# A change to a kernel

A Trainium2 kernel in Tile for eight cores. Each change is traced through the code before it is run; then its result is given, and at the end why.

## The inputs

From the reference program:

~~~python
kernel_name = 'mk_xattn_ffn_d1_seqx_r4_da4cec'
~~~

The reference program's inputs, by name, type and shape, before any split over the cores:

~~~text
x: bfloat16 [16, 100, 256]
ctx_1024: bfloat16 [16, 361, 256]
L0_xattn_Wq: bfloat16 [256, 256]
L0_xattn_bq: bfloat16 [256]
L0_xattn_Wk: bfloat16 [256, 256]
L0_xattn_bk: bfloat16 [256]
L0_xattn_Wv: bfloat16 [256, 256]
L0_xattn_bv: bfloat16 [256]
L0_xattn_Wo: bfloat16 [256, 256]
L0_xattn_bo: bfloat16 [256]
L0_ffn_gate_w: bfloat16 [32, 256]
L0_ffn_gate_bias: bfloat16 [32]
L0_ffn_w_gate: bfloat16 [32, 128, 256]
L0_ffn_w_up: bfloat16 [32, 128, 256]
L0_ffn_w_down: bfloat16 [32, 256, 128]
L0_ffn_sh_gate: bfloat16 [256, 256]
L0_ffn_sh_up: bfloat16 [256, 256]
L0_ffn_sh_down: bfloat16 [256, 256]
~~~

## The kernel

This version passes the check below.

~~~python
import concourse.bass as bass
import concourse.tile as tile
from concourse import mybir
from concourse.libnrt import get_dma_mask_from_physical, logical_to_physical_core_id
F32 = mybir.dt.float32
BF = mybir.dt.bfloat16
FH = mybir.dt.float16
ACT = mybir.ActivationFunctionType
ALU = mybir.AluOpType
AX = mybir.AxisListType
ALL = [list(range(8))]
ENG = mybir.EngineType
NEG = -1e30
T = 100
NE = 4
def input_shard_spec():
    eight = ("core_a", "core_b", "hbm")
    return {
        "x": (eight, None, None),
        "ctx_1024": (eight, None, None),
        "L0_ffn_w_gate": (eight, None, None),
        "L0_ffn_w_up": (eight, None, None),
        "L0_ffn_w_down": (eight, None, None),
    }
def kernel(tc, ins, outs):
    nc = tc.nc
    out = outs[0]
    V, S, G, PE, SP = nc.vector, nc.scalar, nc.gpsimd, nc.tensor, nc.sync
    with tc.tile_pool(name="cst", bufs=1) as cst, \
            tc.tile_pool(name="wk", bufs=2) as wk, \
            tc.tile_pool(name="ex", bufs=9) as exp_, \
            tc.tile_pool(name="psA", bufs=4, space=bass.MemoryType.PSUM) as psA, \
            tc.tile_pool(name="psB", bufs=2, space=bass.MemoryType.PSUM) as psB, \
            tc.tile_pool(name="psY", bufs=2, space=bass.MemoryType.PSUM) as psY, \
            tc.manual_schedule(engines={ENG.PE, ENG.DVE, ENG.Activation, ENG.Pool, ENG.SP}):
        def bank(pool, dt=F32):
            return pool.tile([128, 512 if dt == F32 else 1024], dt, name="bank")
        steps = []
        def at(t, fn, *args):
            steps.append((t, len(steps), fn, args))
        def load(eng, name, shape, src):
            t = cst.tile(shape, BF, name=name)
            eng.dma_start(out=t[:], in_=src)
            return t
        W = {n: ins["L0_" + n] for n in ("xattn_Wq", "xattn_Wk", "xattn_Wv", "xattn_Wo", "xattn_bq", "xattn_bk",
                                         "xattn_bv", "xattn_bo", "ffn_gate_w", "ffn_gate_bias", "ffn_w_gate",
                                         "ffn_w_up", "ffn_w_down", "ffn_sh_gate", "ffn_sh_up", "ffn_sh_down")}
        bqk = cst.tile([128, 2, 2], BF, name="bqk")
        xt = load(SP, "xt", [T, 2, 256], ins["x"][:, :, :].rearrange("b t d -> t b d"))
        cx = load(S, "cx", [T, 2, 256], ins["ctx_1024"][:, 0:T, :].rearrange("b t d -> t b d"))
        wkk = load(SP, "wkk", [128, 2, 256], W["xattn_Wk"][:, :].rearrange("(c p) n -> p c n", p=128))
        S.dma_start(out=bqk[:, :, 1], in_=W["xattn_bk"][:].rearrange("(c p) -> p c", p=128))
        wq = load(SP, "wq", [128, 2, 256], W["xattn_Wq"][:, :].rearrange("(c p) n -> p c n", p=128))
        S.dma_start(out=bqk[:, :, 0], in_=W["xattn_bq"][:].rearrange("(c p) -> p c", p=128))
        wng = load(SP, "wng", [128, NE, 256], W["ffn_w_gate"][:, :, :].rearrange("e i h -> i e h"))
        wnu = load(SP, "wnu", [128, NE, 256], W["ffn_w_up"][:, :, :].rearrange("e i h -> i e h"))
        wnd = load(SP, "wnd", [128, NE, 2, 128], W["ffn_w_down"][:, :, :].rearrange("e (p c) i -> p e c i", c=2))
        wv = load(SP, "wv", [128, 2, 256], W["xattn_Wv"][:, :].rearrange("(c p) n -> p c n", p=128))
        bvb = load(SP, "bvb", [T, 256], W["xattn_bv"][:].unsqueeze(0).to_broadcast([T, 256]))
        wo = load(SP, "wo", [128, 2, 256], W["xattn_Wo"][:, :].rearrange("(c p) n -> p c n", p=128))
        bob = load(SP, "bob", [T, 256], W["xattn_bo"][:].unsqueeze(0).to_broadcast([T, 256]))
        gwn = load(SP, "gwn", [32, 256], W["ffn_gate_w"][:, :])
        gbb = load(SP, "gbb", [T, 32], W["ffn_gate_bias"][:].unsqueeze(0).to_broadcast([T, 32]))
        sng = load(SP, "sng", [128, 2, 256], W["ffn_sh_gate"][:, :].rearrange("(s i) h -> i s h", i=128))
        snu = load(SP, "snu", [128, 2, 256], W["ffn_sh_up"][:, :].rearrange("(s i) h -> i s h", i=128))
        snd = load(SP, "snd", [128, 2, 256], W["ffn_sh_down"][:, :].rearrange("(p c) i -> p c i", c=2))
        idf = cst.tile([128, 128], F32, name="idf")
        V.memset(idf[:], 0.0)
        mkq = cst.tile([T, T], BF, name="mkq")
        V.memset(mkq[:], 0.0)
        mkk = cst.tile([T, T], BF, name="mkk")
        V.memset(mkk[:], 0.0)
        half = cst.tile([T, 2], F32, name="half")
        V.memset(half[:], -0.5)
        warm = cst.tile([T, 2], F32, name="warm")
        S.activation(out=warm[:], in_=half[:], func=ACT.Exp)
        G.affine_select(out=idf[:], in_=idf[:], compare_op=ALU.not_equal, fill=1.0, base=0,
                        pattern=[[-1, 128]], channel_multiplier=1)
        G.affine_select(out=mkq[:], in_=mkq[:], compare_op=ALU.is_ge, fill=NEG, base=0,
                        pattern=[[-1, T]], channel_multiplier=1)
        G.affine_select(out=mkk[:], in_=mkk[:], compare_op=ALU.is_ge, fill=NEG, base=0,
                        pattern=[[1, T]], channel_multiplier=-1)
        one = cst.tile([128, 2], F32, name="one")
        V.memset(one[:, 0:1], 0.0)
        V.memset(one[:, 1:2], 1.0)
        for j in range(4):
            V.memset(one[32 * j:32 * j + 16, 0:1], 1.0)
            V.memset(one[32 * j:32 * j + 16, 1:2], 0.0)
        oneq = cst.tile([128, 2], F32, name="oneq")
        V.tensor_scalar(out=oneq[:], in0=one[:], scalar1=0.25, scalar2=None, op0=ALU.mult)
        mst = [cst.tile([T, 2, 272], FH, name=f"mst{b}") for b in range(2)]
        cmb = [cst.tile([T, 128], FH, name=f"cmb{b}") for b in range(2)]
        gsp = [cst.tile([T, 12], F32, name=f"gsp{b}") for b in range(2)]
        tog = [cst.tile([T, 8], F32, name=f"tog{b}") for b in range(2)]
        V.memset(mst[0][:], 0.0)
        idb = cst.tile([128, 128], BF, name="idb")
        V.tensor_copy(out=idb[:], in_=idf[:])
        idh = cst.tile([128, 128], FH, name="idh")
        V.tensor_copy(out=idh[:], in_=idf[:])
        va = cst.tile([T, 2, 16, 17], FH, name="va")
        bkf = cst.tile([128, 2, 2], F32, name="bkf")
        bqp = cst.tile([128, 2, 2], F32, name="bqp")
        def more_constants():
            G.memset(va[:, :, :, 16:17], 1.0)
            G.memset(mst[1][:], 0.0)
            for b in range(2):
                G.memset(cmb[b][:], 0.0)
                G.memset(gsp[b][:], -1e30)
        def biases():
            for p in range(2):
                V.tensor_scalar(out=bkf[:, :, p], in0=bqk[:, :, 1], scalar1=1.0, scalar2=one[:, p:p + 1],
                                op0=ALU.add, op1=ALU.mult)
            V.tensor_scalar(out=bkf[:], in0=bkf[:], scalar1=-1.0, scalar2=None, op0=ALU.add)
            for p in range(2):
                V.tensor_scalar(out=bqp[:, :, p], in0=bqk[:, :, 0], scalar1=oneq[:, p:p + 1], scalar2=None,
                                op0=ALU.mult)
        def normalise(t, dst, src):
            st = wk.tile([T, 6], F32, name="st")
            mv = wk.tile([T, 2], F32, name="mv")
            ve = wk.tile([T, 1], F32, name="ve")
            rs = wk.tile([T, 1], F32, name="rs")
            at(t, lambda: V.bn_stats(out=st[:], in_=src))
            at(t + .40, lambda: V.bn_aggr(out=mv[:], in_=st[:]))
            at(t + .54, lambda: V.tensor_scalar(out=ve[:], in0=mv[:, 1:2], scalar1=1e-5, scalar2=None, op0=ALU.add))
            at(t + .75, lambda: G.tensor_tensor(out=rs[:], in0=ve[:], in1=half[:, 0:1], op=ALU.pow))
            at(t + 1.40, lambda: V.tensor_scalar(out=dst, in0=src, scalar1=mv[:, 0:1], scalar2=rs[:],
                                                 op0=ALU.subtract, op1=ALU.mult))
        xn = cst.tile([T, 2, 256], FH, name="xn")
        xnT = [cst.tile([128, 2, T], FH, name=f"xnT{b}") for b in range(2)]
        qq = [cst.tile([128, 2, 2, T], FH, name=f"qq{b}") for b in range(2)]
        kk = [cst.tile([128, 2, 2, T], FH, name=f"kk{p}") for p in range(2)]
        ctT = cst.tile([128, 2, 200], BF, name="ctT")
        def ctx_transposed():
            ps = bank(psY, BF)
            for c in range(2):
                for b in range(2):
                    PE.transpose(out=ps[:, c * 200 + b * T:c * 200 + (b + 1) * T],
                                 in_=cx[:, b, 128 * c:128 * c + 128], identity=idb[0:T, 0:T])
            S.copy(out=ctT[:].rearrange("p c t -> p (c t)"), in_=ps[:, 0:400])
        def masked(m, dst, src, mul, add):
            if m == 0:
                V.tensor_scalar(out=dst, in0=src, scalar1=mul, scalar2=add, op0=ALU.mult, op1=ALU.add)
            else:
                S.activation(out=dst, in_=src, func=ACT.Identity, scale=mul, bias=add)
        def keys(t, m):
            box = []
            def mm():
                box.append(bank(psY))
                for c in range(2):
                    PE.matmul(box[0][:, 0:200], wkk[:, c, 128 * m:128 * m + 128], ctT[:, c, :],
                              start=c == 0, stop=c == 1)
            def evac(p):
                masked(m, kk[p][:, m].rearrange("p b k -> p (b k)"), box[0][:, 0:200],
                       one[:, p:p + 1], bkf[:, m, p:p + 1])
            at(t, mm)
            for p in range(2):
                at(t + .7 + .4 * p, evac, p)
        def x_transposed(b):
            ps = bank(psB, FH)
            for c in range(2):
                PE.transpose(out=ps[:, T * c:T * c + T], in_=xn[:, b, 128 * c:128 * c + 128],
                             identity=idh[0:T, 0:T])
            V.tensor_copy(out=xnT[b][:].rearrange("p c t -> p (c t)"), in_=ps[:, 0:200])
        def queries(t, b, m, dt=.6):
            box = []
            def mm():
                box.append(bank(psB))
                for c in range(2):
                    PE.matmul(box[0][:, 0:T], wq[:, c, 128 * m:128 * m + 128], xnT[b][:, c, :],
                              start=c == 0, stop=c == 1)
            def evac(p):
                masked(m, qq[b][:, p, m, :], box[0][:, 0:T], oneq[:, p:p + 1], bqp[:, m, p:p + 1])
            at(t, mm)
            for p in range(2):
                at(t + dt + .3 * p, evac, p)
        mine = [cst.tile([128, 768], BF, name=f"mine{k}") for k in range(NE)]
        wall = [cst.tile([128, 8, 768], BF, name=f"wall{k}") for k in range(NE)]
        wsh = cst.tile([128, 2, 768], BF, name="wsh")
        every = [cst.tile([T, 7, 256], BF, name=f"every{b}") for b in range(2)]
        ob = [cst.tile([T, 256], BF, name=f"ob{b}") for b in range(2)]
        def transpose6(t, dst, g, u, d, eng, gap=(0, 0, 0)):
            box = []
            def pair(n, two):
                if not box:
                    box.append(bank(psY, BF))
                for i, src in enumerate(two):
                    PE.transpose(out=box[0][:, 256 * n + 128 * i:256 * n + 128 * i + 128], in_=src, identity=idb[:])
            def copy():
                if eng is S:
                    S.copy(out=dst, in_=box[0][:, 0:768])
                else:
                    V.tensor_copy(out=dst, in_=box[0][:, 0:768])
            at(t + gap[0], pair, 0, (g[:, 0:128], g[:, 128:256]))
            at(t + gap[1], pair, 1, (u[:, 0:128], u[:, 128:256]))
            at(t + gap[2], pair, 2, d)
            at(t + gap[2] + .45, copy)
        def send(k):
            cc.remote_dma_broadcast_einops(wall[k][:], mine[k][:], remote_sem=cc.sems[k], repeat="R p f -> S p R f")
        x1 = cst.tile([T, 2, 256], F32, name="x1")
        h32 = cst.tile([T, 2, 256], F32, name="h32")
        hT = cst.tile([128, 2, 2, T], FH, name="hT")
        hTf = cst.tile([128, 2, 2, T], F32, name="hTf")
        xb = cst.tile([T, 2, 256], F32, name="xb")
        gwT = cst.tile([128, 2, 32], F32, name="gwT")
        cT = [cst.tile([128, T], FH, name=f"cT{b}") for b in range(2)]
        mq4 = mkq[:].unsqueeze(1).to_broadcast([T, 4, T])
        mk4 = mkk[:].unsqueeze(1).to_broadcast([T, 4, T])
        def attend(b, t1, tm1, tmax, t2, tm2, t3):
            ps1 = [None] * 4
            ps2 = [None] * 4
            q2 = wk.tile([128, 2, 2, T], FH, name="q2")
            pt = wk.tile([T, 4, 400], FH, name="pt")
            def view(ps):
                return ps[0:T, 0:400].rearrange("q (p c k) -> q p c k", p=2, c=2)
            def masks(ps, j, m4):
                ps[j] = bank(psA)
                PE.matmul(ps[j][0:T, 0:400].rearrange("q (s k) -> q s k", s=4), idb[0:T, 0:T], m4,
                          start=True, stop=False)
            def scores1(p, c):
                for j in range(4):
                    r = slice(32 * j, 32 * j + 32)
                    PE.matmul(view(ps1[j])[:, p, c, :], qq[b][r, p, c, :], kk[p][r, c, b, :],
                              start=False, stop=p == 1 and c == 1)
            def rowmax(j):
                V.tensor_reduce(
                    out=mst[b][:, :, 0:256].rearrange("q p (c x) -> q p c x", c=2)[:, :, :, 32 * j + 16],
                    in_=view(ps1[j]), axis=AX.X, op=ALU.max)
            def maxT():
                box["pm"] = bank(psB)
                pm = box["pm"]
                for p in range(2):
                    for c in range(2):
                        s = 2 * p + c
                        PE.matmul(pm[:, T * s:T * s + T],
                                  mst[b][:, p, 16 * p + 128 * c:16 * p + 128 * c + 128],
                                  idh[0:T, 0:T], start=True, stop=True)
            def addmax():
                pm = box["pm"]
                V.tensor_tensor(out=q2[:].rearrange("x p c q -> x (p c q)"),
                                in0=qq[b][:].rearrange("x p c q -> x (p c q)"), in1=pm[:, 0:400], op=ALU.add)
            def scores2(p, c):
                for j in range(4):
                    r = slice(32 * j, 32 * j + 32)
                    PE.matmul(view(ps2[j])[:, p, c, :], kk[p][r, c, b, :], q2[r, p, c, :],
                              start=False, stop=p == 1 and c == 1)
            def expo(j):
                S.activation(out=pt[:, j, :], in_=ps2[j][0:T, 0:400], func=ACT.Exp)
            box = {}
            for j in range(4):
                at(tm1[j], masks, ps1, j, mq4)
                at(tmax[j], rowmax, j)
                at(tm2[j], masks, ps2, j, mk4)
                at(t2 + 1.3 + .39 * j, expo, j)
            for p in range(2):
                for c in range(2):
                    at(t1 + .05 * (2 * p + c), scores1, p, c)
                    at(t2 + 1.05 + .05 * (2 * p + c), scores2, p, c)
            at(t2, maxT)
            at(t2 + .5, addmax)
            rz = wk.tile([T, 16], F32, name="rz")
            on = wk.tile([T, 256], FH, name="on")
            oT = wk.tile([128, 2, T], FH, name="oT")
            def values(j):
                if j == 0:
                    box["po"] = bank(psB)
                for p in range(2):
                    for c in range(2):
                        s, h = 2 * p + c, 8 * c + 2 * j + p
                        PE.matmul(box["po"][0:T, 17 * h:17 * h + 17], pt[:, j, T * s:T * s + T], va[:, b, h, :],
                                  start=True, stop=True)
            def norm_o():
                pv = box["po"][0:T, 0:272].rearrange("q (h d) -> q h d", d=17)
                V.reciprocal(out=rz[:], in_=pv[:, :, 16])
                V.tensor_tensor(out=on[:].rearrange("q (h d) -> q h d", d=16), in0=pv[:, :, 0:16],
                                in1=rz[:].unsqueeze(2).to_broadcast([T, 16, 16]), op=ALU.mult)
            def oTs():
                ps = bank(psB, FH)
                for c in range(2):
                    PE.transpose(out=ps[:, T * c:T * c + T], in_=on[:, 128 * c:128 * c + 128],
                                 identity=idh[0:T, 0:T])
                V.tensor_copy(out=oT[:].rearrange("p c t -> p (c t)"), in_=ps[:, 0:200])
            def project_o():
                pw = bank(psB)
                for c in range(2):
                    PE.matmul(pw[0:T, 0:256], oT[:, c, :], wo[:, c, :], start=c == 0, stop=c == 1)
                V.tensor_tensor(out=x1[:, b, :], in0=pw[0:T, 0:256], in1=xb[:, b, :], op=ALU.add)
            def hTs():
                ps = bank(psB)
                for c in range(2):
                    PE.transpose(out=ps[:, T * c:T * c + T], in_=h32[:, b, 128 * c:128 * c + 128],
                                 identity=idf[0:T, 0:T])
                S.copy(out=hT[:, b].rearrange("x c t -> x (c t)"), in_=ps[:, 0:200])
                V.tensor_copy(out=hTf[:, b].rearrange("x c t -> x (c t)"), in_=ps[:, 0:200])
            for j in range(4):
                at(t2 + 1.8 + .39 * j, values, j)
            at(t3, norm_o)
            at(t3 + .75, oTs)
            at(t3 + 1.2, project_o)
            normalise(t3 + 1.9, h32[:, b, :], x1[:, b, :])
            at(t3 + 3.7, hTs)
            route(b, t3 + 4.4)
        def project_v(b):
            G.tensor_tensor(out=xb[:, b, :], in0=xt[:, b, :], in1=bob[:], op=ALU.add)
            ps = bank(psB)
            for c in range(2):
                PE.matmul(ps[0:T, 0:256], ctT[:, c, T * b:T * b + T], wv[:, c, :], start=c == 0, stop=c == 1)
            V.tensor_tensor(out=va[:, b, :, 0:16], in0=ps[0:T, 0:256].rearrange("k (h d) -> k h d", d=16),
                            in1=bvb[:].rearrange("k (h d) -> k h d", d=16), op=ALU.add)
        def gate_transposed():
            ps = bank(psB, BF)
            for c in range(2):
                PE.transpose(out=ps[:, 32 * c:32 * c + 32], in_=gwn[:, 128 * c:128 * c + 128],
                             identity=idb[0:32, 0:32])
            V.tensor_copy(out=gwT[:].rearrange("p c e -> p (c e)"), in_=ps[:, 0:64])
        def route(b, t):
            ex = wk.tile([T, 32], F32, name="ex")
            sc = wk.tile([T, 32], F32, name="sc")
            sb = wk.tile([T, 32], F32, name="sb")
            q4 = sb[:].rearrange("t (g m) -> t g m", m=4)
            hl = wk.tile([T, 2, 8, 2], F32, name="hl")
            m1 = wk.tile([T, 2, 8], F32, name="m1")
            m2 = wk.tile([T, 8], F32, name="m2")
            gm = wk.tile([T, 12], F32, name="gm")
            ma = wk.tile([T, 32], F32, name="ma")
            toe = wk.tile([T, 8], F32, name="toe")
            mr = wk.tile([T, 32], F32, name="mr")
            w = wk.tile([T, 32], F32, name="w")
            wsum = wk.tile([T, 1], F32, name="wsum")
            def logits():
                pl = bank(psB)
                for c in range(2):
                    PE.matmul(pl[0:T, 0:32], hTf[:, b, c, :], gwT[:, c, :], start=c == 0, stop=c == 1)
                S.activation(out=ex[:], in_=pl[0:T, 0:32], func=ACT.Exp, scale=-1.0)
            def transposed():
                ps = bank(psB, FH)
                PE.transpose(out=ps[:, 0:T], in_=cmb[b][:], identity=idh[0:T, 0:T])
                V.tensor_copy(out=cT[b][:], in_=ps[:, 0:T])
            at(t, logits)
            chain = (
                lambda: V.tensor_scalar(out=ex[:], in0=ex[:], scalar1=1.0, scalar2=None, op0=ALU.add),
                lambda: V.reciprocal(out=sc[:], in_=ex[:]),
                lambda: V.tensor_tensor(out=sb[:], in0=sc[:], in1=gbb[:], op=ALU.add),
                lambda: V.tensor_tensor(out=hl[:, 0], in0=q4[:, :, 0:2], in1=q4[:, :, 2:4], op=ALU.max),
                lambda: V.tensor_tensor(out=hl[:, 1], in0=q4[:, :, 0:2], in1=q4[:, :, 2:4], op=ALU.min),
                lambda: V.tensor_tensor(out=m1[:], in0=hl[:, :, :, 0], in1=hl[:, :, :, 1], op=ALU.max),
                lambda: V.tensor_tensor(out=m2[:], in0=hl[:, 0, :, 0], in1=hl[:, 0, :, 1], op=ALU.min),
                lambda: V.tensor_tensor(out=m2[:], in0=m2[:], in1=m1[:, 1], op=ALU.max),
                lambda: V.tensor_tensor(out=gsp[b][:, 0:8], in0=m1[:, 0], in1=m2[:], op=ALU.add),
                lambda: V.max(out=tog[b][:], in_=gsp[b][:, 0:8]),
                lambda: V.memset(tog[b][:, 4:8], -1e30),
                lambda: V.match_replace(out=gm[:], in_to_replace=tog[b][:], in_values=gsp[b][:], imm_value=-2e30),
                lambda: V.scalar_tensor_tensor(out=ma[:].rearrange("t (g m) -> t g m", m=4),
                                               in0=gm[:, 0:8].unsqueeze(2).to_broadcast([T, 8, 4]), scalar=-1e29,
                                               in1=q4, op0=ALU.is_le, op1=ALU.mult),
                lambda: V.max(out=toe[:], in_=ma[:]),
                lambda: V.match_replace(out=mr[:], in_to_replace=toe[:], in_values=ma[:], imm_value=-1e30),
                lambda: V.scalar_tensor_tensor(out=w[:], in0=mr[:], scalar=-1e29, in1=sc[:],
                                               op0=ALU.is_le, op1=ALU.mult, accum_out=wsum[:]),
                lambda: V.tensor_scalar(out=wsum[:], in0=wsum[:], scalar1=1e-20, scalar2=None, op0=ALU.add),
                lambda: V.reciprocal(out=wsum[:], in_=wsum[:]),
                lambda: V.tensor_scalar(out=cmb[b][:, 0:32], in0=w[:], scalar1=wsum[:], scalar2=1.25,
                                        op0=ALU.mult, op1=ALU.mult),
            )
            for i, fn in enumerate(chain):
                at(t + .75 + .22 * i, fn)
            at(t + .8 + .22 * len(chain), transposed)
        yy = [None, None]
        a1s = {}
        def weights(n):
            if n == 0:
                return None, [wsh[:, s, :] for s in range(2)]
            k, m = divmod(n - 1, 2)
            rs = range(4 * m, 4 * m + 4)
            return [4 * r + k for r in rs], [wall[k][:, r, :] for r in rs]
        def up(b, n):
            es, wts = weights(n)
            nt = len(wts) * T
            pg = bank(psA)
            pu = bank(psA)
            th = exp_.tile([128, 400], FH, name="th")
            us = exp_.tile([128, 400], FH, name="us")
            gs = exp_.tile([128, 400], FH, name="gs")
            a1 = exp_.tile([128, 400], FH, name="a1")
            a1s[b, n] = a1
            for o, ps in ((0, pg), (256, pu)):
                for i, w_ in enumerate(wts):
                    for c in range(2):
                        PE.matmul(ps[:, T * i:T * i + T], w_[:, o + 128 * c:o + 128 * c + 128], hT[:, b, c, :],
                                  start=c == 0, stop=c == 1)
            S.activation(out=th[:, 0:nt], in_=pg[:, 0:nt], func=ACT.Tanh, scale=0.5)
            S.mul(out=us[:, 0:nt], in_=pu[:, 0:nt], mul=0.5 if es is None else 1.0)
            V.scalar_tensor_tensor(out=gs[:, 0:nt], in0=th[:, 0:nt], scalar=1.0, in1=pg[:, 0:nt],
                                   op0=ALU.add, op1=ALU.mult)
            V.tensor_tensor(out=a1[:, 0:nt], in0=gs[:, 0:nt], in1=us[:, 0:nt], op=ALU.mult)
        def scale(b, n):
            es, wts = weights(n)
            if es is None:
                return
            pc = bank(psB)
            for i, e in enumerate(es):
                PE.matmul(pc[:, T * i:T * i + T], idh[:, e:e + 1].to_broadcast([128, 128]), cT[b][:],
                          start=True, stop=True)
            cs = exp_.tile([128, 400], FH, name="cs")
            S.copy(out=cs[:], in_=pc[:, 0:400])
            act = exp_.tile([128, 400], FH, name="act")
            (V if b == 1 and n > 5 else G).tensor_tensor(out=act[:], in0=a1s[b, n][:], in1=cs[:], op=ALU.mult)
            a1s[b, n] = act
        def down(b, n):
            es, wts = weights(n)
            if n == 0:
                yy[b] = bank(psY)
            act = a1s[b, n]
            for i, w_ in enumerate(wts):
                for c in range(2):
                    PE.matmul(yy[b][:, T * c:T * c + T], w_[:, 512 + 128 * c:512 + 128 * c + 128],
                              act[:, T * i:T * i + T], start=n == 0 and i == 0 and c == 0,
                              stop=n == 8 and i == 3 and c == 1)
        def finish(b):
            yT = wk.tile([128, 2, T], FH, name="yT")
            V.tensor_copy(out=yT[:].rearrange("p c t -> p (c t)"), in_=yy[b][:, 0:200])
            ps = bank(psB, FH)
            for c in range(2):
                PE.transpose(out=ps[0:T, 128 * c:128 * c + 128], in_=yT[:, c, :], identity=idh[:])
            V.tensor_tensor(out=ob[b][:].rearrange("t (h c) -> t c h", c=2),
                            in0=ps[0:T, 0:256].rearrange("t (c h) -> t c h", c=2),
                            in1=x1[:, b, :].rearrange("t (h c) -> t c h", c=2), op=ALU.add)
        ov = out[:, :, :].rearrange("(r b) t h -> t r b h", r=8)
        def gather(b):
            for arm in tc.SwitchCoreId([mybir.EngineType.Pool, mybir.EngineType.SP], n=128):
                rank = arm.logical % 8
                phys = [logical_to_physical_core_id(arm.logical - rank + r) for r in range(8)]
                mask = [get_dma_mask_from_physical(phys[r], phys[0]) for r in range(8)]
                if rank:
                    cc.remote_dma(every[b][:, rank - 1, :], ob[b][:], remote_sem=cc.sems[NE + b],
                                  pid=phys[0] % 8, routing_id=arm.pa.rid, dma_engine_mask=mask[rank])
                else:
                    SP.dma_start(out=ov[:, 0, b, :], in_=ob[b][:])
                    cc.wait_inc(cc.sems[NE + b], sum(bin(m).count("1") for m in mask[1:]), acquire=[every[b][:]])
                    SP.dma_start(out=ov[:, 1:8, b, :], in_=every[b][:])
        normalise(10.9, xn[:, 0, :], xt[:, 0, :])
        normalise(11.25, xn[:, 1, :], xt[:, 1, :])
        at(11.5, ctx_transposed)
        at(12.1, biases)
        at(12.6, more_constants)
        keys(12.45, 0)
        at(12.7, x_transposed, 0)
        keys(12.9, 1)
        queries(13.4, 0, 0)
        queries(13.5, 0, 1)
        for k in range(NE):
            transpose6((14.05, 15.4, 16.4, 17.3)[k], mine[k][:], wng[:, k, :], wnu[:, k, :],
                       (wnd[:, k, 0, :], wnd[:, k, 1, :]), S, ((0, .25, .8), (0, 0, 0), (0, 0, 0), (0, 0, 0))[k])
            at((15.9, 16.9, 17.6, 18.3)[k], send, k)
        at(17.0, x_transposed, 1)
        queries(17.75, 1, 0, 1.0)
        queries(17.8, 1, 1, .5)
        at(19.0, project_v, 0)
        at(20.9, project_v, 1)
        for s in range(2):
            transpose6(21.4 + .7 * s, wsh[:, s, :], sng[:, s, :], snu[:, s, :],
                       (snd[:, 0, 128 * s:128 * s + 128], snd[:, 1, 128 * s:128 * s + 128]), S)
        at(21.3, gate_transposed)
        attend(0, 15.0, (10.8, 10.9, 11.9, 12.0), (15.3, 15.8, 16.3, 16.8), 17.4, (16.0, 16.5, 17.0, 17.3), 21.0)
        attend(1, 21.0, (19.4, 19.8, 20.2, 20.6), (21.6, 22.1, 23.0, 24.3), 24.8, (22.2, 22.7, 23.6, 24.8), 28.3)
        seq = [(up, 0, 0), (up, 0, 1), (up, 0, 2), (up, 0, 3), (up, 0, 4), (down, 0, 0)]
        for n in range(1, 5):
            seq += [(scale, 0, n), (up, 0, n + 4), (down, 0, n)]
        seq += [(up, 1, 0), (down, 1, 0)]
        for n in range(5, 9):
            seq += [(scale, 0, n), (up, 1, n - 4), (down, 0, n)]
        seq += [(finish, 0), (gather, 0)]
        for n in range(1, 5):
            seq += [(scale, 1, n), (up, 1, n + 4), (down, 1, n)]
        seq += [(scale, 1, 5), (scale, 1, 6)]
        for n in range(5, 9):
            seq += [(down, 1, n)] + ([(scale, 1, n + 2)] if n < 7 else [])
        seq += [(finish, 1), (gather, 1)]
        cost = {up: .82, scale: .2, down: .41, finish: .2, gather: 0}
        t = 26.4
        for fn, *args in seq:
            at(t, fn, *args)
            t += cost[fn]
        with tc.collective(replica_groups=ALL, shared_outs=[w[:] for w in wall + every], sems=NE + 2) as cc:
            for k, (_, _, fn, args) in enumerate(sorted(steps, key=lambda s: s[:2])):
                fn(*args)
                if fn is send and args[0] == NE - 1:
                    for k in range(NE):
                        cc.wait_inc(cc.sems[k], 16, acquire=[wall[k][:]])
~~~

## The check

Each version is built for the chip and then run in the instruction-level simulator with its race detector on. The run must end, and the outputs must be finite and agree with the reference within bounds. A version can fail by a data race, a semaphore race, a deadlock, NaN or inf, wrong values, a read of memory that it has not written, or a refusal by the build. The simulator fills memory that was never written with NaN and refuses most reads of bytes that still belong to an earlier tile. Tile gives a tile its slot at its first write; tiles of one tag take their slots in the order in which the code first writes them, while other ready work may be reordered; a deadlock over slots is found when the kernel is built. The race detector takes semaphore waits and drains, with what follows from them, as order. Queue order serves between TensorE's matmuls and transposes, except in the row-tile case below; on another engine it does not order a compute instruction's write after an earlier compute instruction's read, whatever the distance. It also counts as data races, when nothing orders them, two engines on one PSUM bank and 32-partition quadrant, reads included; two matmuls from different row tiles of one tiling mode into one bank and quadrant; and two Pool instructions in which different Q7 cores both read or both write the same 16 partitions, the cores being counted from each operand's start partition. A wait on an engine's compute instruction covers its earlier compute instructions. Most reads of SBUF or PSUM bytes last written under another tensor's name are refused, padding included.

## Change 1, to the kernel above

~~~diff
--- before.py
+++ after.py
@@ -1,3 +1,4 @@
+import heapq
 import concourse.bass as bass
 import concourse.tile as tile
 from concourse import mybir
@@ -38,6 +39,7 @@
         steps = []
         def at(t, fn, *args):
             steps.append((t, len(steps), fn, args))
+        later = at
         def load(eng, name, shape, src):
             t = cst.tile(shape, BF, name=name)
             eng.dma_start(out=t[:], in_=src)
@@ -137,8 +139,8 @@
                     PE.transpose(out=ps[:, c * 200 + b * T:c * 200 + (b + 1) * T],
                                  in_=cx[:, b, 128 * c:128 * c + 128], identity=idb[0:T, 0:T])
             S.copy(out=ctT[:].rearrange("p c t -> p (c t)"), in_=ps[:, 0:400])
-        def masked(m, dst, src, mul, add):
-            if m == 0:
+        def masked(on_vector, dst, src, mul, add):
+            if on_vector:
                 V.tensor_scalar(out=dst, in0=src, scalar1=mul, scalar2=add, op0=ALU.mult, op1=ALU.add)
             else:
                 S.activation(out=dst, in_=src, func=ACT.Identity, scale=mul, bias=add)
@@ -150,7 +152,7 @@
                     PE.matmul(box[0][:, 0:200], wkk[:, c, 128 * m:128 * m + 128], ctT[:, c, :],
                               start=c == 0, stop=c == 1)
             def evac(p):
-                masked(m, kk[p][:, m].rearrange("p b k -> p (b k)"), box[0][:, 0:200],
+                masked(m == 0, kk[p][:, m].rearrange("p b k -> p (b k)"), box[0][:, 0:200],
                        one[:, p:p + 1], bkf[:, m, p:p + 1])
             at(t, mm)
             for p in range(2):
@@ -169,7 +171,7 @@
                     PE.matmul(box[0][:, 0:T], wq[:, c, 128 * m:128 * m + 128], xnT[b][:, c, :],
                               start=c == 0, stop=c == 1)
             def evac(p):
-                masked(m, qq[b][:, p, m, :], box[0][:, 0:T], oneq[:, p:p + 1], bqp[:, m, p:p + 1])
+                masked(m == 0 or b == 1, qq[b][:, p, m, :], box[0][:, 0:T], oneq[:, p:p + 1], bqp[:, m, p:p + 1])
             at(t, mm)
             for p in range(2):
                 at(t + dt + .3 * p, evac, p)
@@ -250,7 +252,7 @@
                 at(tm1[j], masks, ps1, j, mq4)
                 at(tmax[j], rowmax, j)
                 at(tm2[j], masks, ps2, j, mk4)
-                at(t2 + 1.3 + .39 * j, expo, j)
+                at(t2 + 1.5 + .39 * j, expo, j)
             for p in range(2):
                 for c in range(2):
                     at(t1 + .05 * (2 * p + c), scores1, p, c)
@@ -292,20 +294,25 @@
                 S.copy(out=hT[:, b].rearrange("x c t -> x (c t)"), in_=ps[:, 0:200])
                 V.tensor_copy(out=hTf[:, b].rearrange("x c t -> x (c t)"), in_=ps[:, 0:200])
             for j in range(4):
-                at(t2 + 1.8 + .39 * j, values, j)
+                at(t2 + 2.0 + .39 * j, values, j)
             at(t3, norm_o)
-            at(t3 + .75, oTs)
-            at(t3 + 1.2, project_o)
-            normalise(t3 + 1.9, h32[:, b, :], x1[:, b, :])
-            at(t3 + 3.7, hTs)
-            route(b, t3 + 4.4)
-        def project_v(b):
-            G.tensor_tensor(out=xb[:, b, :], in0=xt[:, b, :], in1=bob[:], op=ALU.add)
-            ps = bank(psB)
-            for c in range(2):
-                PE.matmul(ps[0:T, 0:256], ctT[:, c, T * b:T * b + T], wv[:, c, :], start=c == 0, stop=c == 1)
-            V.tensor_tensor(out=va[:, b, :, 0:16], in0=ps[0:T, 0:256].rearrange("k (h d) -> k h d", d=16),
-                            in1=bvb[:].rearrange("k (h d) -> k h d", d=16), op=ALU.add)
+            at(t3 + .7, oTs)
+            at(t3 + 1.3, project_o)
+            normalise(t3 + 2.25, h32[:, b, :], x1[:, b, :])
+            at(t3 + 4.15, hTs)
+            route(b, t3 + 5.3)
+        def project_v(t, b, t_add):
+            box = []
+            def mm():
+                box.append(bank(psB))
+                for c in range(2):
+                    PE.matmul(box[0][0:T, 0:256], ctT[:, c, T * b:T * b + T], wv[:, c, :], start=c == 0, stop=c == 1)
+            def add():
+                V.tensor_tensor(out=va[:, b, :, 0:16], in0=box[0][0:T, 0:256].rearrange("k (h d) -> k h d", d=16),
+                                in1=bvb[:].rearrange("k (h d) -> k h d", d=16), op=ALU.add)
+                G.tensor_tensor(out=xb[:, b, :], in0=xt[:, b, :], in1=bob[:], op=ALU.add)
+            at(t, mm)
+            at(t_add, add)
         def gate_transposed():
             ps = bank(psB, BF)
             for c in range(2):
@@ -387,11 +394,11 @@
                     for c in range(2):
                         PE.matmul(ps[:, T * i:T * i + T], w_[:, o + 128 * c:o + 128 * c + 128], hT[:, b, c, :],
                                   start=c == 0, stop=c == 1)
-            S.activation(out=th[:, 0:nt], in_=pg[:, 0:nt], func=ACT.Tanh, scale=0.5)
-            S.mul(out=us[:, 0:nt], in_=pu[:, 0:nt], mul=0.5 if es is None else 1.0)
-            V.scalar_tensor_tensor(out=gs[:, 0:nt], in0=th[:, 0:nt], scalar=1.0, in1=pg[:, 0:nt],
-                                   op0=ALU.add, op1=ALU.mult)
-            V.tensor_tensor(out=a1[:, 0:nt], in0=gs[:, 0:nt], in1=us[:, 0:nt], op=ALU.mult)
+            later(.5, lambda: S.activation(out=th[:, 0:nt], in_=pg[:, 0:nt], func=ACT.Tanh, scale=0.5))
+            later(.9, lambda: S.mul(out=us[:, 0:nt], in_=pu[:, 0:nt], mul=0.5 if es is None else 1.0))
+            later(1.0, lambda: V.scalar_tensor_tensor(out=gs[:, 0:nt], in0=th[:, 0:nt], scalar=1.0, in1=pg[:, 0:nt],
+                                                      op0=ALU.add, op1=ALU.mult))
+            later(1.4, lambda: V.tensor_tensor(out=a1[:, 0:nt], in0=gs[:, 0:nt], in1=us[:, 0:nt], op=ALU.mult))
         def scale(b, n):
             es, wts = weights(n)
             if es is None:
@@ -401,10 +408,12 @@
                 PE.matmul(pc[:, T * i:T * i + T], idh[:, e:e + 1].to_broadcast([128, 128]), cT[b][:],
                           start=True, stop=True)
             cs = exp_.tile([128, 400], FH, name="cs")
-            S.copy(out=cs[:], in_=pc[:, 0:400])
             act = exp_.tile([128, 400], FH, name="act")
-            (V if b == 1 and n > 5 else G).tensor_tensor(out=act[:], in0=a1s[b, n][:], in1=cs[:], op=ALU.mult)
+            a1 = a1s[b, n]
             a1s[b, n] = act
+            eng = V if b == 1 and n > 6 else G
+            later(.3, lambda: S.copy(out=cs[:], in_=pc[:, 0:400]))
+            later(.7, lambda: eng.tensor_tensor(out=act[:], in0=a1[:], in1=cs[:], op=ALU.mult))
         def down(b, n):
             es, wts = weights(n)
             if n == 0:
@@ -448,41 +457,52 @@
         queries(13.4, 0, 0)
         queries(13.5, 0, 1)
         for k in range(NE):
-            transpose6((14.05, 15.4, 16.4, 17.3)[k], mine[k][:], wng[:, k, :], wnu[:, k, :],
+            transpose6((14.05, 15.9, 16.9, 18.7)[k], mine[k][:], wng[:, k, :], wnu[:, k, :],
                        (wnd[:, k, 0, :], wnd[:, k, 1, :]), S, ((0, .25, .8), (0, 0, 0), (0, 0, 0), (0, 0, 0))[k])
-            at((15.9, 16.9, 17.6, 18.3)[k], send, k)
-        at(17.0, x_transposed, 1)
-        queries(17.75, 1, 0, 1.0)
-        queries(17.8, 1, 1, .5)
-        at(19.0, project_v, 0)
-        at(20.9, project_v, 1)
+            at((16.4, 17.6, 18.6, 19.6)[k], send, k)
+        project_v(16.5, 0, 18.1)
+        at(19.5, x_transposed, 1)
+        queries(20.0, 1, 0, .3)
+        queries(20.05, 1, 1, .9)
+        project_v(21.0, 1, 21.5)
         for s in range(2):
-            transpose6(21.4 + .7 * s, wsh[:, s, :], sng[:, s, :], snu[:, s, :],
+            transpose6(22.5 + .2 * s, wsh[:, s, :], sng[:, s, :], snu[:, s, :],
                        (snd[:, 0, 128 * s:128 * s + 128], snd[:, 1, 128 * s:128 * s + 128]), S)
-        at(21.3, gate_transposed)
-        attend(0, 15.0, (10.8, 10.9, 11.9, 12.0), (15.3, 15.8, 16.3, 16.8), 17.4, (16.0, 16.5, 17.0, 17.3), 21.0)
-        attend(1, 21.0, (19.4, 19.8, 20.2, 20.6), (21.6, 22.1, 23.0, 24.3), 24.8, (22.2, 22.7, 23.6, 24.8), 28.3)
-        seq = [(up, 0, 0), (up, 0, 1), (up, 0, 2), (up, 0, 3), (up, 0, 4), (down, 0, 0)]
-        for n in range(1, 5):
-            seq += [(scale, 0, n), (up, 0, n + 4), (down, 0, n)]
-        seq += [(up, 1, 0), (down, 1, 0)]
-        for n in range(5, 9):
-            seq += [(scale, 0, n), (up, 1, n - 4), (down, 0, n)]
-        seq += [(finish, 0), (gather, 0)]
-        for n in range(1, 5):
-            seq += [(scale, 1, n), (up, 1, n + 4), (down, 1, n)]
-        seq += [(scale, 1, 5), (scale, 1, 6)]
-        for n in range(5, 9):
-            seq += [(down, 1, n)] + ([(scale, 1, n + 2)] if n < 7 else [])
-        seq += [(finish, 1), (gather, 1)]
+        at(23.45, gate_transposed)
+        attend(0, 15.2, (10.8, 10.9, 11.9, 12.0), (16.1, 16.6, 17.1, 17.6), 18.1, (16.7, 17.7, 18.2, 18.3), 21.7)
+        attend(1, 21.75, (20.15, 20.55, 20.95, 21.3), (22.4, 23.0, 24.75, 25.2), 25.7, (22.95, 23.6, 25.3, 25.8),
+               28.9)
+        seq = [[(up, 0, 0)]] + [[(up, 0, n)] for n in range(1, 6)]
+        ups = [(0, 6), (0, 7), (0, 8)] + [(1, n) for n in range(9)]
+        tiles = [(b, n) for b in range(2) for n in range(1, 9)]
+        seq[3].append((down, 0, 0))
+        for i, (b, n) in enumerate(tiles):
+            step = [(scale, b, n)]
+            if i < len(ups):
+                step.append((up, *ups[i]))
+            if i:
+                step.append((down, *tiles[i - 1]))
+            if (b, n) == (1, 1):
+                step += [(finish, 0), (gather, 0), (down, 1, 0)]
+            seq.append(step)
+        seq.append([(down, 1, 8), (finish, 1), (gather, 1)])
         cost = {up: .82, scale: .2, down: .41, finish: .2, gather: 0}
-        t = 26.4
-        for fn, *args in seq:
-            at(t, fn, *args)
-            t += cost[fn]
+        t = 27.4
+        for step in seq:
+            for fn, *args in step:
+                at(t, fn, *args)
+                t += cost[fn] + (.5 if fn is scale and len(step) == 2 else 0)
         with tc.collective(replica_groups=ALL, shared_outs=[w[:] for w in wall + every], sems=NE + 2) as cc:
-            for k, (_, _, fn, args) in enumerate(sorted(steps, key=lambda s: s[:2])):
+            todo = [(t, i, fn, args) for t, i, fn, args in steps]
+            heapq.heapify(todo)
+            count = len(todo)
+            while todo:
+                now, _, fn, args = heapq.heappop(todo)
+                del steps[:]
                 fn(*args)
+                for dt, _, f, a in steps:
+                    heapq.heappush(todo, (now + dt, count, f, a))
+                    count += 1
                 if fn is send and args[0] == NE - 1:
                     for k in range(NE):
                         cc.wait_inc(cc.sems[k], 16, acquire=[wall[k][:]])
~~~

### Trace

1. Hunks in diff order.
- `import heapq`, and `later = at`: a second name for appending to `steps`.
- `masked` takes a boolean. `keys` passes `m == 0`. `queries` passes `m == 0 or b == 1`, so `qq[1]` for m=1 moves from ScalarE to VectorE, reading a psB bank.
- `expo` moves to t2+1.5, `values` to t2+2.0, and the tail of `attend` shifts (oTs, project_o, normalise, hTs, route).
- `project_v` splits into `mm` and `add` (psB bank, `va`, `xb`).
- `up` and `scale` defer their evacuations through `later` (psA `pg`/`pu`, psB `pc`, tags th/us/gs/a1/cs/act). The engine test becomes `n > 6`.
- New times for the transposes, sends, queries and attends; a new `seq`.
- The sorted loop becomes a heap.

2. The heap. `todo` copies `steps`, then each trip does `del steps[:]`, runs `fn`, and pushes what `later` appended with `now + dt` and a fresh `count`. Could a comparison reach the functions? Initial indices are 0..n-1 and `count` starts at n, so the second field is unique. `at` closes over the same list that `del` empties, so no step runs twice. The heap runs until empty, so no deferred evacuation is lost. The wait block still fires after send 3.

3. Lambda capture. Could deferred lambdas see a later call's tiles? `pg, pu, th, us, gs, a1, nt, es` are locals of one `up` call; `cs, pc, act, a1, eng` are locals of one `scale` call, and `a1 = a1s[b, n]` is taken before the entry is replaced by `act`. Each lambda holds its own tiles.

4. Times of `seq`. t=27.4: up(0,0) 27.4, up1 28.22, up2 29.04, up3 29.86, down(0,0) 30.68, up4 31.09, up5 31.91, scale(0,1) 32.73. Step i=0 has length 2, so it costs .2+.5+.82=1.52; i=1 starts at 34.25, and i=1..7 cost 1.43 each, so i=8 starts at 44.26. Steps i=12..15 have no up and cost 1.11.

5. Is `cT` written before `scale` reads it? route(0) is at 21.7+5.3=27.0; `transposed` is at 27.0+.8+.22*19=31.98, before 32.73. For b=1: 28.9+5.3=34.2, `transposed` 39.18, before 44.26. `hT[0]` is at 25.85, before 27.4. `hT[1]` is at 33.05; up(1,0) falls at i=3, 37.11+.2=37.31. All closed.

6. Is `act` written before `down` reads it? scale at s writes `act` at s+.7. down(0,1) is in step i=1 at 34.25+.2+.82=35.27; `act` came at 33.43. In the tail, step i=13 runs its scale at s and the down of tile 12 at s+.7; that tile's `act` came at s-1.11+.7. The last down(1,8) is at s+1.11 against s+.7. For n=0, a1 (28.8) precedes down(0,0) at 30.68. down(1,0) runs in step i=8, before down(1,1) at i=9, so its `start` clears the bank first. down(0,8) precedes finish(0) in that step.

7. psA, 4 slots. up(0,0) at 27.4 takes the slots of ps2[0] and ps2[1] of attend 1, read by expo at 27.2 and 27.59. Can the second slot come free, being read later in code order? expo(1) needs only scores2, at 26.75..26.9, earlier on TensorE. ScalarE meets it before the deferred `th` (27.9) and `us` (28.3), so it does not wait behind something that needs `pu`. up(0,1) at 28.22 needs expo 2 (27.98) and 3 (28.37); before them ScalarE needs only up(0,0)'s matmuls, already issued. up(0,2) at 29.04 needs `pg`/`pu` of up(0,0), last read at 28.4. Later ups are at least .82 apart, so two ups occupy the four slots and the third comes 1.64 later, past the 1.0 readers. No cycle.

8. psA in the attends. Attend 0: ps2 masks 16.7, 17.7, 18.2, 18.3 follow rowmax 16.1, 16.6, 17.1, 17.6. Attend 1 ps1 masks 20.15, 20.55, 20.95, 21.3 follow expo 19.6, 19.99, 20.38, 20.77. Its ps2 masks 22.95, 23.6, 25.3, 25.8 follow rowmax 22.4, 23.0, 24.75, 25.2. scores2 at 26.75 follows the last mask.

9. psB, 2 slots, the tight stretch: x_transposed 19.5, queries 20.0 (read 20.3, 20.6), queries 20.05 (read 20.95, 21.25), `po` at 20.1 (until norm_o 21.7), project_v(1) at 21.0 (read 21.5). Does `po` wait for something behind it? It needs the evacuation at 20.6 on VectorE, whose input matmul is at 20.0 and whose constants are old; VectorE has nothing before it that needs `po`. project_v(1) needs the slot freed at 21.25, whose matmul is at 20.05. norm_o needs values(3) at 21.27, behind project_v(1) on TensorE, but nothing needed by the 21.25 read waits on norm_o. No cycle.

10. psB elsewhere: project_v(0) 16.5 to 18.1 and maxT 18.1 to 18.6; oTs 22.4, project_o 23.0, gate 23.45; pm 25.7 to 26.2 with hTs 25.85; logits 27.0; `po` 27.7 to 28.9; then oTs 29.6, project_o 30.2, `transposed` 31.98, pc 32.73 to 33.03, hTs 33.05. Never three held at once.

11. psY: transposes at 14.05, 15.9, 16.9, 18.7 with copies 15.3, 16.35, 17.35, 19.15; sends 16.4, 17.6, 18.6, 19.6 follow their `mine` copies. yy[0] lives from 30.68 to 45.69; yy[1] starts at 45.89 in the other slot.

12. SBUF rotation, 9 slots per tag. a1 number i+6 is written in step i and needs slot i-3: (1,0) takes (0,0), released at down(0,0); (1,1) at i=4 takes (0,1), read at i=0. (1,0) itself lasts to i=8, and no up takes its slot afterwards. act and cs live about one step.

13. Operands. The moved query evacuation is VectorE `tensor_scalar` from PSUM to an FH SBUF tile with [128,1] F32 scalars, the form already used for m=0; the PSUM page allows VectorE to read PSUM. The deferred Pool multiply reads a1 and cs, both in SBUF. `qq[1]` is complete at 21.25, before scores1 at 21.75. `va[:,1]` (21.5) precedes 27.7, `xb` precedes project_o at 23.0 and 30.2, and `gwT` (23.45) precedes logits.

14. Engine pairs on a bank (tanh on ScalarE, gs on VectorE, both on `pg`) are ordinary tile accesses that the framework serializes. Remote sends and waits keep their semaphores and counts; gather(0) still follows finish(0) and gather(1) follows finish(1).

15. Weighing: every moved read follows its write in issue order, and both tight slot handovers resolve. The riskiest access is `po` at 20.1 taking the third psB bank; the evacuation at 20.6, dependent only on earlier matmuls, frees it. The forecast is a pass.

Verdict before the run: it passes the check (chance of passing: 86 in 100).

### Result

The version passed the check.

## Why change 1 passed

A near version read memory that it had not written, or went out of bounds:

~~~text
concourse.bass_interp.WorkerFailure: Worker process crashed during simulation: 1 (exit code 1), 2 (exit code 1), 3 (exit code 1), 4 (exit code 1), 5 (exit code 1), 6 (exit code 1), 7 (exit code 1), 8 (exit code 1)
Worker 1 raised RuntimeError: Attempt to read data for sbuf tensor act_1545 (id: 226) accessed memory that's potentially conflicting with
- act_1064 (line 411, id: 183)
(The other workers' errors are in this exception's `raised`, and on stderr.)
~~~

From that version to this one:

~~~diff
--- before.py
+++ after.py
@@ -492,5 +492,5 @@
             for fn, *args in step:
                 at(t, fn, *args)
-                t += cost[fn]
+                t += cost[fn] + (.5 if fn is scale and len(step) == 2 else 0)
         with tc.collective(replica_groups=ALL, shared_outs=[w[:] for w in wall + every], sems=NE + 2) as cc:
             todo = [(t, i, fn, args) for t, i, fn, args in steps]
~~~

The place that decides is the end of `seq`. `scale` pushes the write of `act` with `later(.7, ...)`, so it is issued .7 after the `scale` step, and `down` must be popped from the heap after it. The final list `[(down, 1, 8), (finish, 1), (gather, 1)]` follows a two-item step, `(scale, 1, 8)` and `(down, 1, 7)`.

In the near version `t += cost[fn]` put `down(1, 8)` at .2 + .41 = .61 after that `scale`. The matmuls reading `act` were therefore issued before the multiply that writes it. Tile gives a tile its slot at its first write, so the read met bytes still belonging to an earlier tile. The message says this of `act_1545` and `act_1064`; that these are tile (1, 8) and the tile nine earlier in the tag, (0, 7), is likely, as the message names no `(b, n)`.

Other steps were safe even there: in the tail, `down` of tile 13 came .81 after its `scale`, and with an `up` in the step the gap is larger. The added `.5 if fn is scale and len(step) == 2` moves `down(1, 8)` to 1.11 against .7. The deciding rules are the checker's refusal of reads of bytes that still belong to an earlier tile and the heap order in the code.

On a chip. No chip run of this version is shown, and a pass in the simulator leaves that open.

The trace in hindsight. The forecast was right. Step 6 decided it: it put the last `down(1, 8)` at s+1.11 against the `act` write at s+.7, which is the margin the near version lacked (.61). Step 15 ranked the psB handover at `po` as riskiest, though the near run broke at the last `down`, whose margin is .41. The pass settles the doubts of steps 7 and 9 on psA and psB handovers. Step 14 relied on the framework to serialize engine pairs on one bank, as Tile does.

To carry over. When a producer's write is deferred by a fixed delay in a time-ordered schedule, recount the gap to its consumer at the loop's last, shorter steps. There dropped filler work can bring the read ahead of the first write.
